# A change to a kernel

A Trainium2 kernel in raw Bass for eight cores. Each change is traced through the code before it is run; then its result is given, and at the end why.

## The inputs

From the reference program:

~~~python
kernel_name = 'mk_recurrent_d1_jaxref_1024_bcd5c4'
~~~

The reference program's inputs, by name, type and shape, before any split over the cores:

~~~text
L0_attn_x: float32 [2, 8192, 1024]
L0_attn_ln_w: float32 [1024]
L0_attn_ln_b: float32 [1024]
L0_attn_A_log: float32 [1024, 16]
L0_attn_B_mat: float32 [1024, 16]
L0_attn_C_mat: float32 [1024, 16]
L0_attn_D_vec: float32 [1024]
L0_attn_out_w: float32 [1024, 1024]
L0_attn_out_b: float32 [1024]
L0_attn_ln2_w: float32 [1024]
L0_attn_ln2_b: float32 [1024]
L0_attn_ffn1_w: float32 [4096, 1024]
L0_attn_ffn1_b: float32 [4096]
L0_attn_ffn2_w: float32 [1024, 4096]
L0_attn_ffn2_b: float32 [1024]
L0_ffn_Wr: float32 [1024, 8]
L0_ffn_rb: float32 [8]
L0_ffn_W1: float32 [8, 1024, 2048]
L0_ffn_W2: float32 [8, 2048, 1024]
L0_ffn_W3: float32 [8, 1024, 2048]
L0_ffn_Ws1: float32 [1024, 2048]
L0_ffn_Ws2: float32 [2048, 1024]
L0_ffn_Ws3: float32 [1024, 2048]
~~~

## The kernel

This version passes the check below. Parts that the changes do not touch are left out, as marked.

~~~python
import numpy as np
import contextlib
import concourse.bass as bass
import concourse.mybir as mybir
from concourse.bass_utils import run_bass_kernel_spmd
from concourse.bass_core_rust import IndirectOffsetOnAxis
F32 = mybir.dt.float32
I32 = mybir.dt.int32
AF = mybir.ActivationFunctionType
OP = mybir.AluOpType
AX = mybir.AxisListType
D = 1024
DG = 8
# ... lines 14 to 17 left out
TOWN = 2048
# ... lines 19 to 29 left out
ITEMS = [("S", g) for g in range(8)]
# ... lines 31 to 33 left out
NI = len(ITEMS)
NB_OF = [8 if k == "M" else 16 for k, _ in ITEMS]
NT_OF = [1 if k == "M" else 2 for k, _ in ITEMS]
FIRST = [sum(NB_OF[:i]) for i in range(NI + 1)]
NBLOCKS = FIRST[NI]
EVN = [sum(NT_OF[:i]) for i in range(NI + 1)]
LANDN = [[sum(1 for j in range(8, i) if NT_OF[j] > t) for i in range(NI + 1)] for t in range(2)]
SMALLN = [sum(n for n, (k, _) in zip(NB_OF[:i], ITEMS) if k == "M") for i in range(NI + 1)]
def transpose_order():
    for it in range(NI):
# ... lines 44 to 51 left out
def ap(handle, offset, pattern):
    return bass.AP(handle, offset, pattern)
def blocks_per_q(it):
    return NB_OF[it] // 4
def last_block(Q):
    it, q = divmod(Q, 4)
    return FIRST[it] + (q + 1) * blocks_per_q(it)
def last_unit(Q):
    return 2 * Q + 2
def unit_of(b):
    it = max(i for i in range(NI) if FIRST[i] <= b)
# ... lines 63 to 65 left out
def side_group(it, i):
    if it + 1 >= NI:
# ... lines 68 to 79 left out
class Chain:
    def __init__(self, sem):
        self.sem = sem
        self.n = 0
    def up(self):
        self.n += 1
        return self.sem
def build_program():
    nc = bass.Bass("TRN2", target_bir_lowering=False)
    def inp(name, shape):
        return nc.dram_tensor(name, shape, F32, kind="ExternalInput")
    dx = inp("x", [TOWN, D])
    dxp = inp("xp", [PRE, D])
    dxT = inp("xT", [D, PRE + TOWN])
# ... lines 94 to 113 left out
    dxn = nc.dram_tensor("xn_d", [TOWN, D], F32)
    drc = nc.dram_tensor("rc_d", [2, PRE + TOWN], F32)
    dsh = nc.dram_tensor("sh_d", [TOWN, D], F32)
    deo = nc.dram_tensor("eo_d", [EOROWS, D], F32)
    dyT = nc.dram_tensor("yT_d", [D, TOWN], F32)
    dxl = nc.dram_tensor("xl_d", [D, PRE + TOWN], F32)
    dout = nc.dram_tensor("out", [TOWN, D], F32, kind="ExternalOutput")
    with contextlib.ExitStack() as ES:
# ... lines 122 to 135 left out
        SC = sbuf("SC", 9216)
# ... lines 137 to 139 left out
        PW = {n: sbuf("P%d" % n, 128) for n in (384, 768, 1536, 3072)}
        Dsb, lnw_c, lnb_c, lnbm = sbuf("Dsb", 8), sbuf("lnw_c", 8), sbuf("lnb_c", 8), sbuf("lnbm", 24)
        ln2w_c, ln2b_c, ffn1b_c = sbuf("ln2w_c", 8), sbuf("ln2b_c", 8), sbuf("ffn1b_c", 32)
        rb_r, mask_r, wr = sbuf("rb_r", 8), sbuf("mask_r", 3), sbuf("wr", 64)
        epsc = sbuf("epsc", 1)
        mv, r1, sq, tv = sbuf("mv", 128), sbuf("r1", 64), sbuf("sq", 64), sbuf("tv", 64)
        nm, bnb = sbuf("nm", 2), sbuf("bnb", 24)
        RCc, RCt = sbuf("RCc", 128), sbuf("RCt", 128)
        LG, SE, M1, M2, MS = (sbuf(n, 128) for n in ("LG", "SE", "M1", "M2", "MS"))
        T1 = sbuf("T1", 128)
        mx, mn, SM = sbuf("mx", 32), sbuf("mn", 32), sbuf("SM", 160)
        WX, WS = sbuf("WX", 32), sbuf("WS", 16)
        PF, BL = sbuf("PF", 32), sbuf("BL", 32)
        PI, WT, TOK = sbuf("PI", 32, I32), sbuf("WT", 92, I32), sbuf("TOK", NBLK, I32)
        PS = ES.enter_context(nc.psum_tensor("PS", [128, 4096], F32))
        def bank(i, lo=0, n=512):
            return PS[:, i * 512 + lo:i * 512 + lo + n]
        def sem(name):
            return ES.enter_context(nc.semaphore(name))
        cst = sem("cst")
        wsA, wsB, wsC = ([sem("ws%s%d" % (c, i)) for i in range(2)] for c in "ABC")
        h_pe, o1_pe, o_pe, sl_r, g_r, t_pe, gt_r = (
            sem(n) for n in ("h_pe", "o1_pe", "o_pe", "sl_r", "g_r", "t_pe", "gt_r"))
# ... lines 163 to 169 stand in the diff
        px_ld, pst_r = [sem("px_ld%d" % i) for i in range(4)], sem("pst_r")
        rv_r, rs_r, rc_r, rct_r, rc_st = (sem(n) for n in ("rv_r", "rs_r", "rc_r", "rct_r", "rc_st"))
        lg_pe, lg_ev, rk_ev, m_r, rk_pe, oh_r, tk_pe, tok_r, wt_r = (
            sem(n) for n in ("lg_pe", "lg_ev", "rk_ev", "m_r", "rk_pe", "oh_r", "tk_pe", "tok_r", "wt_r"))
        wd_r, we_r = sem("wd_r"), sem("we_r")
        land = [sem("land0"), sem("land1")]
        nx_ld, nrc_ld = [sem("nx_ld%d" % i) for i in range(4)], [sem("nrc_ld%d" % i) for i in range(2)]
        nrm_p, nrm_c, nrm_st = sem("nrm_p"), sem("nrm_c"), [sem("nrm_st%d" % i) for i in range(4)]
        xp_ld, pf_done = sem("xp_ld"), sem("pf_done")
# ... lines 179 to 185 stand in the diff
            sem(n) for n in ("t1_pe", "t1_ev", "f1_pe", "gl_r", "f2a_pe", "f2_pe"))
        sf_r, tf3_r, tf4_r = sem("sf_r"), sem("tf3_r"), sem("tf4_r")
        x1b_r, s_ev, c21_r = sem("x1b_r"), sem("s_ev"), sem("c21_r")
        sh_ld, oi = [sem("sh_ld0"), sem("sh_ld1")], sem("oi")
        e1_ld, e2_ld = sem("e1_ld"), sem("e2_ld")
        cmb_r, gs_r, out_r, oc = sem("cmb_r"), sem("gs_r"), sem("out_r"), [sem("oc%d" % i) for i in range(4)]
        NCST = 16 * 15
        WA = [w * UNIT for w in range(2)]
        WB = [(2 + w) * UNIT for w in range(2)]
        WC = [(4 + w) * UNIT for w in range(2)]
        YT, XN1, SH, F2B = 0, 2048, 4096, 6144
        OWN, OWY = 7168, 8192
        NRC = 8192
        ydone_at, normed_at = {}, {}
        def own_x(k):
            ch, dg = divmod(k, DG)
# ... lines 202 to 207 stand in the diff
            for dst, src in ((triu, dtriu), (ones, dones), (ccol, dcol)):
                sp.dma_start(dst[:, :], src.ap()).then_inc(cst, 16)
            for dst, src, n in ((crow, drow, 246), (rb_r, drb, 8), (mask_r, dmask, 3)):
                sp.dma_start(dst[:, :], ap(src, 0, [[0, 128], [1, n]])).then_inc(cst, 16)
            for dst, src in ((Dsb, dD), (lnw_c, dlnw), (lnb_c, dlnb), (ln2w_c, dln2w), (ln2b_c, dln2b)):
                sp.dma_start(dst[:, :], ap(src, 0, [[1, 128], [128, DG]]),
                             allow_slow_non_contiguous=True).then_inc(cst, 16)
            sp.dma_start(ffn1b_c[:, :], ap(dffn1b, 0, [[1, 128], [128, 32]]),
                         allow_slow_non_contiguous=True).then_inc(cst, 16)
            for t in range(NPT):
                if t >= 4:
                    sp.wait_ge(pst_r, t - 3)
                else:
                    sp.wait_ge(cb_r, 1)
                    sp.wait_ge(asig_r, 1)
                o = (t % 4) * 1024
                sp.dma_start(SC[:, o:o + 1024], ap(dxp, t * 128 * D, [[D, 128], [1, D]])).then_inc(px_ld[t % 4], 16)
            def norm_x(c):
                if c >= 4:
                    sp.wait_ge(nrm_st[c % 4], 16 * (c // 4))
                x = (c % 4) * 2048
                sp.dma_start(SC[:, x:x + 2048],
                             ap(dxT, c * 256, [[PRE + TOWN, 128], [128 * (PRE + TOWN), DG], [1, 256]])
                             ).then_inc(nx_ld[c % 4], 16)
            def norm_rc(c):
                if c >= 2:
                    sp.wait_ge(nrm_p, c - 1)
                r = NRC + (c % 2) * 512
                sp.dma_start(SC[:, r:r + 512],
                             ap(drc, c * 256, [[0, 128], [PRE + TOWN, 2], [1, 256]])).then_inc(nrc_ld[c % 2], 16)
            def norm(lo, hi, rc_rows):
                for c in range(lo, lo + 4):
                    norm_x(c)
                sp.wait_ge(rc_st, rc_rows)
# ... lines 242 to 245 left out
                for k in range(4):
                    sp.wait_ge(nrm_st[k], 16 * ((hi - 1 - k) // 4 + 1))
            sp.wait_ge(pst_r, NPT)
            norm(0, 24, 32)
            for dg in range(DG):
                if dg > 0:
                    sp.wait_ge(pf_done, dg)
                sp.dma_start(SC[:, 0:PRE],
                             ap(dxl, dg * 128 * (PRE + TOWN), [[PRE + TOWN, 128], [1, PRE]])).then_inc(xp_ld, 16)
            sp.wait_ge(pf_done, DG)
            norm(24, 32, 64)
            for k in range(2):
                sp.dma_start(SC[:, OWN + k * 512:OWN + (k + 1) * 512], own_x(k)).then_inc(ox_ld[k], 16)
            for k in range(4):
                sp.dma_start(ap(dout, k * 512 * D, [[4 * D, 128], [1, 4 * D]]),
                             ap(dx, k * 512 * D, [[4 * D, 128], [1, 4 * D]])).then_inc(oi, 16)
            for G8 in range(8):
                for q in range(8):
                    QF = G8 * 8 + q
                    w = QF % 2
                    if QF < 2:
                        sp.wait_ge(h_pe, last_block(4 * NI - 2 + QF))
                        sp.dma_start(RING[:, WB[w]:WB[w] + UNIT],
                                     ap(doutw, w * 128 * UNIT, [[UNIT, 128], [1, UNIT]])).then_inc(wo_ld[w], 16)
                    else:
                        sp.wait_ge(f1_pe, (QF - 1) * 2)
                    sp.dma_start(RING[:, WA[w]:WA[w] + UNIT],
                                 ap(dffn1, q * 128 * UNIT, [[UNIT, 128], [1, UNIT]])).then_inc(w1_ld[w], 16)
                    if QF < 2:
                        sp.wait_ge(o_pe, last_unit(4 * NI - 2 + QF))
                    else:
                        sp.wait_ge(f2_pe, (QF - 1) * 2)
                    sp.dma_start(RING[:, WC[w]:WC[w] + UNIT],
                                 ap(dffn2, q * 128 * UNIT, [[UNIT, 128], [1, UNIT]])).then_inc(w2_ld[w], 16)
        def prog_pe(pe):
# ... lines 281 to 299 left out
            def side(it, i):
# ... lines 301 to 307 left out
                if p is not None:
# ... lines 309 to 311 left out
                    for t in range(2):
                        for kc in range(DG):
                            o = kc * 256 + t * 128
                            mm = pe.matmul(bank(7, t * 8, 8), XG[p % 2][:, o:o + 128], wr[:, kc * 8:kc * 8 + 8],
                                           start=(kc == 0), stop=(kc == DG - 1))
# ... lines 317 to 353 left out
            def small_out(it, i):
                Q = it * 4 + i // 2
                w = WC[Q % 2]
                n = SMALLN[it] + i + 1
                if i % 2 == 0:
                    pe.wait_ge(wsC[Q % 2], 16 * (Q // 2 + 1))
# ... lines 360 to 362 left out
                for hc in range(2):
                    for dh in range(2):
                        o = w + (i % 2 * 2 + hc) * 1024 + dh * 512
                        g = GT0 + (n % 2) * 256 + hc * 128
                        mm = pe.matmul(bank(dh), SG[:, g:g + 128], RING[:, o:o + 512],
# ... lines 368 to 378 left out
            def second_products(it, p):
                n = big_before(it) * 8 + p
                b = FIRST[it] + 2 * p
                Q = it * 4 + p // 2
                w = WC[Q % 2] + (p % 2) * 2048
                pe.wait_ge(wsC[Q % 2], 16 * (Q // 2 + 1))
# ... lines 385 to 405 left out
            for it in range(NI):
# ... lines 407 to 410 left out
                for i in range(NB_OF[it]):
                    b = FIRST[it] + i
                    Q = it * 4 + i // bq
                    if i % bq == 0:
                        pe.wait_ge(wsA[Q % 2], 16 * (Q // 2 + 1))
# ... lines 416 to 420 left out
                    for k13, base in ((0, WA[Q % 2]), (1, WB[Q % 2])):
                        if k13 == 1:
# ... lines 423 to 426 left out
                            if i % bq == 0:
                                pe.wait_ge(wsB[Q % 2], 16 * (Q // 2 + 1))
                        for kc in range(DG):
                            if small:
                                o = base + kc * 512 + (i % 2) * 256
                                mm = pe.matmul(bank(7, k13 * 256, 256), xg[:, kc * 256:kc * 256 + 128],
                                               RING[:, o:o + 256], start=(kc == 0), stop=(kc == DG - 1))
                            else:
                                o = base + kc * 512 + (i % 4) * 128
                                mm = pe.matmul(bank(7, k13 * 256, 256), RING[:, o:o + 128],
                                               xg[:, kc * 256:kc * 256 + 256], start=(kc == 0), stop=(kc == DG - 1))
                    mm.then_inc(h_pe, 1)
                    if i == 0:
                        if after_small:
                            small_out(it - 1, 7)
                        elif it > 0:
                            products(first_products(it - 1, 7), o1_pe, it, i)
                            products(second_products(it - 1, 7), o_pe, NI, 0)
                    elif small:
                        side(it, i)
                        small_out(it, i - 1)
                    elif i >= 2 and i % 2 == 0:
                        products(first_products(it, i // 2 - 1), o1_pe, it, i)
                    elif i >= 2:
                        products(second_products(it, i // 2 - 1), o_pe, it, i)
            products(first_products(NI - 1, 7), o1_pe, NI, 0)
# ... lines 453 to 466 stand in the diff
            def x1_transposes(g, j, bk):
                pe.wait_ge(xn1_r, 2 * g + 2)
                for k in range(2):
                    for t in range(2):
                        o = XN1 + t * 1024 + (2 * j + k) * 128
# ... lines 472 to 478 stand in the diff
            def ffn_products(P, g, p):
                QF = P // 2
                q = P % 16
                pe.wait_ge(sf_r, P + 1)
                pe.wait_ge(tf3_r, P + 1)
                if q == 0 and P > 0:
                    pe.wait_ge(s_ev, P // 16)
                for k in range(3):
                    mm = pe.matmul(bank(4 + k), SS[:, k * 128:k * 128 + 128], TB[:, k * 512:k * 512 + 512],
                                   start=(q == 0), stop=(q == 15))
                mm.then_inc(f2a_pe, 1)
                if g is not None:
                    pe.wait_ge(gl_r, 2 * (g * 16 + p) + 2)
                    ffn_side(g, p)
                w = WC[QF % 2] + (P % 2) * 2048
                pe.wait_ge(w2_ld[QF % 2], 16 * (QF // 2 + 1))
                g1, g2 = G[(2 * P) % 4], G[(2 * P + 1) % 4]
                pe.matmul(bank(0), g1[:, 0:128], RING[:, w:w + 512], start=(q == 0), stop=(q == 15))
                pe.matmul(bank(1), g2[:, 0:128], RING[:, w + 1024:w + 1536], start=(q == 0), stop=(q == 15))
                o = 384 + (P % 2) * 128
                pe.matmul(bank(2), SS[:, o:o + 128], RING[:, w + 1536:w + 2048], start=(q == 0), stop=(q == 15))
                pe.wait_ge(tf4_r, P + 1)
                mm = pe.matmul(bank(3), g2[:, 128:256], TB[:, 1536:2048], start=(q == 0), stop=(q == 15))
                mm.then_inc(f2_pe, 1)
# ... lines 503 to 511 stand in the diff
                    QF = P // 2
                    if p % 2 == 0:
                        pe.wait_ge(w1_ld[QF % 2], 16 * (QF // 2 + 1))
                    if p == 0:
# ... lines 516 to 522 stand in the diff
                    for k in range(2):
                        for kc in range(DG):
                            o = WA[QF % 2] + kc * 512 + ((2 * p + k) % 4) * 128
# ... lines 526 to 531 stand in the diff
        def prog_dve(v):
            dc = Chain(dv)
            def bc(t, off, w, dims):
                return ap(t, off, [[w, 128]] + dims)
            def tile_stats(buf, o, base, col, sem_):
                v.bn_stats(bnb[:, base:base + 6], buf[:, o:o + 512]).then_inc(dc.up(), 1)
                v.bn_stats(bnb[:, base + 6:base + 12], buf[:, o + 512:o + 1024]).then_inc(dc.up(), 1)
                v.wait_ge(dv, dc.n)
                v.bn_aggr(mv[:, 2 * col:2 * col + 2], bnb[:, base:base + 12]).then_inc(sem_, 1)
            def pair_stats(p):
                v.wait_ge(xo_ld[p % 2], 32 * (p // 2 + 1))
                for t in range(2):
                    tile_stats(LAND, ((p % 2) * 2 + t) * 1024, 12 * t, NPT + 2 * p + t, var_r)
            def pair_norm(p):
                c = NPT + 2 * p
                v.wait_ge(std_r, p + 1)
                v.reciprocal(r1[:, c:c + 2], sq[:, c:c + 2]).then_inc(dc.up(), 1)
                v.wait_ge(var_r, 2 * p + 2)
                v.wait_ge(dv, dc.n)
                v.scalar_tensor_tensor(nm[:, :], bc(mv, 2 * c, 128, [[2, 2]]), -1.0, r1[:, c:c + 2],
                                       OP.mult, OP.mult).then_inc(dc.up(), 1)
                v.wait_ge(dv, dc.n)
                for t in range(2):
                    o = ((p % 2) * 2 + t) * 1024
# ... lines 556 to 559 left out
            def scan_constants():
# ... lines 561 to 563 left out
                v.tensor_tensor(CB[:, :], SC[:, 128:256], SC[:, 256:384], OP.mult).then_inc(cb_r, 1)
                v.wait_ge(asig_r, 1)
# ... lines 566 to 580 left out
            def pre_stats(t):
                v.wait_ge(px_ld[t % 4], 16 * (t // 4 + 1))
                tile_stats(SC, (t % 4) * 1024, 12 * (t % 2), t, pst_r)
# ... lines 584 to 588 left out
            def rc_cols(lo, hi, dst):
                n = hi - lo
                v.reciprocal(tv[:, lo:hi], sq[:, lo:hi]).then_inc(dc.up(), 1)
# ... lines 592 to 596 left out
            def scan_steps():
                def norm_piece(c):
                    x3 = bc(SC, (c % 4) * 2048, 9216, [[256, DG], [1, 256]])
# ... lines 600 to 602 left out
                    v.tensor_tensor(x3, x3, bc(SC, r, 9216, [[0, DG], [1, 256]]), OP.mult).then_inc(dc.up(), 1)
                    v.wait_ge(dv, dc.n)
                    v.tensor_tensor(x3, x3, bc(SC, r + 256, 9216, [[0, DG], [1, 256]]), OP.add).then_inc(nrm_p, 1)
# ... lines 606 to 612 left out
                for dg in range(DG):
# ... lines 614 to 616 left out
                    for n in range(NST):
                        l = dg * NST + n
                        T = 6144
                        lo, hi = SC[:, 0:3072], SC[:, 3072:6144]
                        for m in (3072, 1536, 768, 384):
                            if m == 3072:
                                yield 3.4
                                if n == 0:
                                    v.wait_ge(xp_ld, 16 * (dg + 1))
# ... lines 626 to 629 left out
                            v.scalar_tensor_tensor(SC[:, T:T + m], lo, PW[m][:, l:l + 1], hi,
                                                   OP.mult, OP.add).then_inc(dc.up(), 1)
                            v.wait_ge(dv, dc.n)
                            lo, hi = SC[:, T:T + m // 2], SC[:, T + m // 2:T + m]
                        v.tensor_tensor_scan(SC[:, T + 384:T + 768], bc(Asig, l, 128, [[0, 384]]), SC[:, T:T + 384],
# ... lines 635 to 637 left out
                        v.tensor_copy(H0[:, l:l + 1], SC[:, T + 767:T + 768]).then_inc(pf_done if last else dc.up(), 1)
                        if last:
                            v.wait_ge(pf_done, dg + 1)
# ... lines 641 to 652 left out
                for k in range(4 * DG):
                    dg = k % DG
                    x = SC[:, OWN + (k % 2) * 512:OWN + (k % 2) * 512 + 512]
                    y = SC[:, OWY + (k % 2) * 512:OWY + (k % 2) * 512 + 512]
# ... lines 657 to 660 left out
                    v.tensor_scalar(y, x, Dsb[:, dg:dg + 1], None, OP.mult).then_inc(dc.up(), 1)
                    v.wait_ge(dv, dc.n)
                    for n in range(NST):
                        l = dg * NST + n
# ... lines 665 to 881 left out
            for it in range(NI):
                small = ITEMS[it][0] == "M"
                for i in range(NB_OF[it]):
# ... lines 885 to 911 left out
                    if it == 2:
                        if i == 11:
                            v.wait_ge(rs_r, 1)
                            v.reciprocal(r1[:, 0:NPT], sq[:, 0:NPT]).then_inc(dc.up(), 1)
# ... lines 916 to 962 left out
            item_out(NI - 1)
            def x1_half(g, t, dh, bk):
                j = (g % 2) * 2 + t
                o = j * 1024 + dh * 512
                if dh == 0:
                    v.wait_ge(x1_ld[j], 16 * (g // 2 + 1))
                    if g == 0 and t == 0:
                        v.wait_ge(ob_ld, 16)
                v.tensor_tensor(LAND[:, o:o + 512], LAND[:, o:o + 512], SG[:, dh * 512:dh * 512 + 512],
                                OP.add).then_inc(dc.up(), 1)
                v.wait_ge(dv, dc.n)
                v.wait_ge(op_pe, 4 * g + 2 * t + dh + 1)
                v.tensor_tensor(LAND[:, o:o + 512], LAND[:, o:o + 512], bank(bk), OP.add).then_inc(x1_r, 1)
                if dh == 1:
                    v.wait_ge(x1_r, 4 * g + 2 * t + 2)
                    tile_stats(LAND, j * 1024, 12 * t, t, var2_r)
            def x1_norm(g):
                v.wait_ge(std2_r, g + 1)
                v.reciprocal(r1[:, 0:2], sq[:, 0:2]).then_inc(dc.up(), 1)
# ... lines 982 to 988 left out
                for t in range(2):
                    o = ((g % 2) * 2 + t) * 1024
                    v.tensor_scalar(SC[:, XN1 + t * 1024:XN1 + (t + 1) * 1024], LAND[:, o:o + 1024],
                                    r1[:, t:t + 1], nm[:, t:t + 1], OP.mult, OP.add).then_inc(xn1_r, 1)
                v.wait_ge(xn1_r, 2 * g + 2)
                if g == 0:
                    v.wait_ge(f2b_ld, 16)
                for t in range(2):
                    o = ((g % 2) * 2 + t) * 1024
                    v.tensor_tensor(LAND[:, o:o + 1024], LAND[:, o:o + 1024], SC[:, F2B:F2B + 1024],
                                    OP.add).then_inc(x1b_r, 1)
            def combine(g, t):
                tl = 2 * g + t
                o = SH + t * 1024
                v.wait_ge(sh_ld[t], 16 * (g + 1))
                v.wait_ge(e1_ld, 16 * (tl + 1))
                v.scalar_tensor_tensor(SC[:, o:o + 1024], EV[:, 0:1024], WX[:, tl:tl + 1], SC[:, o:o + 1024],
                                       OP.mult, OP.add).then_inc(dc.up(), 1)
                v.wait_ge(dv, dc.n)
                v.wait_ge(e2_ld, 16 * (tl + 1))
                v.scalar_tensor_tensor(SC[:, o:o + 1024], EV[:, 1024:2048], WX[:, NT + tl:NT + tl + 1],
                                       SC[:, o:o + 1024], OP.mult, OP.add).then_inc(cmb_r, 1)
            def group_out(g):
                v.wait_ge(f2_pe, 16 * (g + 1))
                if g < 7:
                    v.wait_ge(t1_pe, 4 * (g + 2))
                q = [SC[:, XN1 + k * 512:XN1 + k * 512 + 512] for k in range(4)]
                quarters(q[0], q[1], q[2], q[3], c21_r, s_ev)
                v.wait_ge(c21_r, g + 1)
                v.wait_ge(s_ev, g + 1)
            def finish(g):
                v.wait_ge(x1b_r, 2 * g + 2)
                v.wait_ge(gs_r, 2 * g + 2)
                for t in range(2):
                    o = ((g % 2) * 2 + t) * 1024
                    x = LAND[:, o:o + 1024]
                    v.tensor_tensor(x, x, SC[:, XN1 + t * 1024:XN1 + (t + 1) * 1024], OP.add).then_inc(dc.up(), 1)
                    v.wait_ge(dv, dc.n)
                    v.tensor_tensor(x, x, SC[:, SH + t * 1024:SH + (t + 1) * 1024], OP.mult).then_inc(out_r, 1)
            for t in range(2):
# ... lines 1029 to 1034 stand in the diff
                    P = g * 16 + p
                    v.wait_ge(gl_r, 2 * P + 2)
                    if P == 0:
                        v.wait_ge(o1_pe, npair)
                        v.wait_ge(o_pe, 8 * NI)
                    else:
                        v.wait_ge(f2a_pe, P)
                        if P > 1:
                            v.wait_ge(f2_pe, P - 1)
                    sums(2 * P, P, sf_r)
                    if g > 0 and p == 0:
# ... lines 1046 to 1052 stand in the diff
                    if p == 11:
                        combine(g, 0)
                    if p == 14:
                        combine(g, 1)
                    scan_some(8.0, NBLOCKS + P)
            group_out(7)
            finish(7)
        def prog_act(s):
            def load_pair(p):
                if p >= 2:
                    s.wait_ge(tr_pe, TR[("x", p - 2, 1, 1)])
                    s.wait_ge(xn_st, 32 * (p - 1))
                for t in range(2):
                    o = ((p % 2) * 2 + t) * 1024
                    s.dma_start(LAND[:, o:o + 1024],
                                ap(dx, (2 * p + t) * 128 * D, [[D, 128], [1, D]])).then_inc(xo_ld[p % 2], 16)
            def store_pair(p):
                for t in range(2):
                    o = ((p % 2) * 2 + t) * 1024
                    s.wait_ge(xn_r, 2 * p + t + 1)
                    s.dma_start(ap(dxn, (2 * p + t) * 128 * D, [[D, 128], [1, D]]),
                                LAND[:, o:o + 1024]).then_inc(xn_st, 16)
            def pair_sqrt(p):
                c = NPT + 2 * p
                s.wait_ge(var_r, 2 * p + 2)
                s.activation(sq[:, c:c + 2], ap(mv, 2 * c + 1, [[128, 128], [2, 2]]), AF.Sqrt,
                             bias=epsc[:, 0:1]).then_inc(std_r, 1)
# ... lines 1080 to 1102 left out
                        dst = ap(deo, (SMALL0 + sl * 128) * D, [[D, 128], [1, D]])
                    s.dma_start(dst, EV[:, t * 1024:(t + 1) * 1024]).then_inc(ev_st[t], 16)
            def norm_out(c):
                x = (c % 4) * 2048
                s.wait_ge(nrm_p, c + 1)
                for dg in range(DG):
                    o = x + dg * 256
                    bias = lnbm[:, (c // 8) * 8 + dg:(c // 8) * 8 + dg + 1] if c < 24 else lnb_c[:, dg:dg + 1]
                    s.activation(SC[:, o:o + 256], SC[:, o:o + 256], AF.Identity, bias=bias,
                                 scale=lnw_c[:, dg:dg + 1]).then_inc(nrm_c, 1)
                s.wait_ge(nrm_c, 8 * (c + 1))
                s.dma_start(ap(dxl, c * 256, [[PRE + TOWN, 128], [128 * (PRE + TOWN), DG], [1, 256]]),
                            SC[:, x:x + 2048]).then_inc(nrm_st[c % 4], 16)
            def scan_out(k):
                ch, dg = divmod(k, DG)
                y = SC[:, OWY + (k % 2) * 512:OWY + (k % 2) * 512 + 512]
                s.wait_ge(y_done, k + 1)
                if k + 2 < 4 * DG:
                    s.dma_start(SC[:, OWN + (k % 2) * 512:OWN + (k % 2) * 512 + 512],
                                own_x(k + 2)).then_inc(ox_ld[k % 2], 16)
                s.activation(y, y, AF.Silu).then_inc(ys_r, 1)
                s.wait_ge(ys_r, k + 1)
                s.dma_start(ap(dyT, dg * 128 * TOWN + ch * 512, [[TOWN, 128], [1, 512]]), y).then_inc(yst[k % 2], 16)
# ... lines 1126 to 1131 stand in the diff
                for hf in range(2):
                    evict_group(("x", 0, t, hf), 2 * t + hf)
            for it in range(NI):
                small = ITEMS[it][0] == "M"
                after_small = it > 0 and ITEMS[it - 1][0] == "M"
                for i in range(NB_OF[it]):
                    b = FIRST[it] + i
                    if (small and i > 0) or (after_small and i == 0):
                        im, jm = (it, i - 1) if small and i > 0 else (it - 1, 7)
                        n = SMALLN[im] + jm + 1
                        s.wait_ge(t_pe, n)
                        if n > 2:
                            s.wait_ge(o_pe, im * 8 + jm - 1 if jm >= 2 else (im - 3) * 8 + 7 + jm)
                        o = GT0 + (n % 2) * 256
                        s.activation(SG[:, o:o + 256], bank(5, 0, 256), AF.Copy).then_inc(gt_r, 1)
                    s.wait_ge(h_pe, b + 1)
                    if b >= 2:
                        s.wait_ge(g_r, b - 1)
                    s.activation(SL[b % 2], bank(7, 256, 256), AF.Silu).then_inc(sl_r, 1)
                    if i == 0 and it > 0:
                        evict_item(it - 1)
                        if ITEMS[it - 1][0] == "M":
                            store_item(it - 1)
# ... lines 1155 to 1166 left out
                    if side_rc(it, i) is not None:
# ... lines 1168 to 1174 left out
                        s.dma_start(ap(drc, o + PRE + TOWN, [[128, n], [1, 128]]),
# ... lines 1176 to 1184 left out
                    if (it, i) == (0, 6):
                        s.wait_ge(cst, NCST)
                        s.activation(Asig[:, :], SC[:, 0:128], AF.Sigmoid).then_inc(asig_r, 1)
                    if it == 2:
                        if i == 10:
                            s.wait_ge(pst_r, NPT)
                            s.activation(sq[:, 0:NPT], ap(mv, 1, [[128, 128], [2, NPT]]), AF.Sqrt,
                                         bias=epsc[:, 0:1]).then_inc(rs_r, 1)
                        if i == 12:
                            s.wait_ge(rv_r, 1)
                            s.activation(sq[:, 0:NPT], tv[:, 0:NPT], AF.Sqrt, bias=epsc[:, 0:1]).then_inc(rs_r, 1)
                    if (it, i) == (8, 1):
                        s.wait_ge(rv_r, 2)
                        s.activation(sq[:, NPT:64], tv[:, NPT:64], AF.Sqrt, bias=epsc[:, 0:1]).then_inc(rs_r, 1)
                    if (it, i) == (8, 5):
                        s.wait_ge(wd_r, 1)
                        s.activation(WX[:, :], WX[:, :], AF.Exp).then_inc(we_r, 1)
                    for c in normed_at.get(b - 1, []):
                        norm_out(c)
                    for k in ydone_at.get(b - 1, []):
                        scan_out(k)
            for k in ydone_at.get(NBLOCKS - 1, []):
                scan_out(k)
            store_item(NI - 1)
            def x1_sqrt(g):
                s.wait_ge(var2_r, 2 * g + 2)
                s.activation(sq[:, 0:2], ap(mv, 1, [[128, 128], [2, 2]]), AF.Sqrt,
                             bias=epsc[:, 0:1]).then_inc(std2_r, 1)
            def x1_evict(g, j, bk):
                s.wait_ge(t1_pe, 4 * g + j + 1)
                if j == 0 and g > 1:
                    s.wait_ge(f1_pe, 16 * (g - 1))
                for k in range(2):
                    dg = 2 * j + k
                    s.activation(XG[g % 2][:, dg * 256:dg * 256 + 256], bank(bk, k * 256, 256), AF.Identity,
# ... lines 1220 to 1226 stand in the diff
                    s.wait_ge(f1_pe, P + 1)
                    if P >= 2:
                        s.wait_ge(f2_pe, P - 1)
                    else:
                        s.wait_ge(o_pe, 8 * NI)
                    for k in range(2):
                        f = 2 * p + k
                        s.activation(G[f % 4][:, :], bank(7, k * 256, 256), AF.Gelu,
                                     bias=ffn1b_c[:, f:f + 1]).then_inc(gl_r, 1)
                    for k in ydone_at.get(NBLOCKS + P - 1, []) if P > 0 else []:
                        scan_out(k)
                    if g < 7 and p == 10:
                        x1_sqrt(g + 1)
                    if g < 7 and p >= 12:
                        x1_evict(g + 1, p - 12, 7)
                    if p == 15:
                        for t in range(2):
                            o = SH + t * 1024
                            s.wait_ge(cmb_r, 2 * g + t + 1)
                            s.activation(SC[:, o:o + 1024], SC[:, o:o + 1024], AF.Silu).then_inc(gs_r, 1)
        def prog_pool(g):
            pc = Chain(po)
            g.memset(epsc[:, :], EPS).then_inc(eps_r, 1)
# ... lines 1250 to 1267 left out
                                OP.subtract).then_inc(done, 1)
            def pair_sums(Q, k):
                it = Q // 4
                if ITEMS[it][0] == "M":
                    return
                p = (Q % 4) * 2 + k
                n = big_before(it) * 8 + p
                w = WC[Q % 2] + k * 2048
                g.wait_ge(wsC[Q % 2], 16 * (Q // 2 + 1))
                if n > 0:
                    g.wait_ge(o1_pe, n)
                sums3(w, t3_r)
                if n > 0:
                    jt, jp = (it, p - 1) if p else ([j for j in range(it) if ITEMS[j][0] != "M"][-1], 7)
                    g.wait_ge(o_pe, jt * 8 + jp + 1)
                g.wait_ge(t3_r, n + 1)
                sum4(w, t4_r)
            for it in range(NI):
                kind, sl = ITEMS[it]
                if it == 8:
                    g.wait_ge(wt_r, 1)
                for q in range(4):
                    Q = it * 4 + q
# ... lines 1291 to 1296 stand in the diff
                    unit(WB[w], dWs3, dW3, it, q, wsB[w])
                    if Q >= 1:
                        pair_sums(Q - 1, 0)
                    if Q >= 2:
                        g.wait_ge(o_pe, last_unit(Q - 2))
                    unit(WC[w], dWs2, dW2, it, q, wsC[w])
                    if Q >= 1:
                        pair_sums(Q - 1, 1)
                    if it >= 7 and it + 1 < NI and q == (3 if it == 7 else 2):
                        nk, nsl = ITEMS[it + 1]
                        if it == 7:
                            g.wait_ge(tok_r, 1)
                            g.wait_ge(xn_st, 16 * NT)
                        for t in range(NT_OF[it + 1]):
                            prev = [j for j in range(8, it + 1) if NT_OF[j] > t]
                            if prev:
                                g.wait_ge(tr_pe, TR[("x", prev[-1], t, 1)])
                            c = 2 * nsl + t if nk == "B" else 2 * NBIG + nsl
# ... lines 1315 to 1334 stand in the diff
                        g.wait_ge(oc[j], 16 * (k // 2))
                    g.dma_start(LAND[:, j * 1024:(j + 1) * 1024], rows(dxn, 2 * k + t)).then_inc(x1_ld[j], 16)
            def store_out(k):
                for t in range(2):
                    j = (k % 2) * 2 + t
                    g.wait_ge(out_r, 2 * k + t + 1)
                    g.dma_start(rows(dout, 2 * k + t), LAND[:, j * 1024:(j + 1) * 1024],
                                accum_op=OP.add).then_inc(oc[j], 16)
            def expert_rows(tl):
                if tl > 0:
                    g.wait_ge(cmb_r, tl)
                else:
                    for tt in range(2):
                        g.wait_ge(ev_st[tt], 16 * sum(1 for n in NT_OF if n > tt))
                for kk, e_ld in ((0, e1_ld), (1, e2_ld)):
                    g.indirect_dma_start(EV[:, kk * 1024:(kk + 1) * 1024], None, ap(deo, 0, [[D, EOROWS], [1, D]]),
# ... lines 1351 to 1356 stand in the diff
            g.wait_ge(o_pe, 8 * NI)
            g.dma_start(SG[:, :], ap(doutb, 0, [[0, 128], [1, D]])).then_inc(ob_ld, 16)
            for k in range(8):
                for p in range(16):
                    P = k * 16 + p
                    QF = P // 2
                    w = WC[QF % 2] + (P % 2) * 2048
                    g.wait_ge(w2_ld[QF % 2], 16 * (QF // 2 + 1))
                    if P > 0:
                        g.wait_ge(f2a_pe, P)
                    sums3(w, tf3_r)
                    if P > 0:
                        g.wait_ge(f2_pe, P)
                    g.wait_ge(tf3_r, P + 1)
                    sum4(w, tf4_r)
# ... lines 1372 to 1379 stand in the diff
                        expert_rows(2 * k)
                    if p == 12:
                        expert_rows(2 * k + 1)
            store_out(7)
            for j in range(4):
                g.wait_ge(oc[j], 16 * 4)
        block = ES.enter_context(nc.Block())
        block.sync(prog_sync)
        block.tensor(prog_pe)
        block.vector(prog_dve)
        block.scalar(prog_act)
        block.gpsimd(prog_pool)
    return nc
def kernel(**inputs):
    f = np.float32
    def arr(name):
        return np.asarray(inputs[name], dtype=f)
    x = np.ascontiguousarray(arr("L0_attn_x"))
    B, S, _ = x.shape
    per = S // 4
    def in_units(w):
        i, o = w.shape
        return np.ascontiguousarray(w.reshape(i // 128, 128, o // 512, 512).transpose(2, 1, 0, 3)).reshape(-1, UNIT)
# ... lines 1403 to 1458 left out
~~~

## The check

Each version is built for the chip and then run in the instruction-level simulator with its race detector on. The run must end, and the outputs must be finite and agree with the reference within bounds. A version can fail by a data race, a semaphore race, a deadlock, NaN or inf, wrong values, a read of memory that it has not written, or a refusal by the build. The simulator fills memory that was never written with NaN and refuses most reads of bytes that still belong to an earlier tile. The race detector takes semaphore waits and drains, with what follows from them, as order. Queue order serves between TensorE's matmuls and transposes, except in the row-tile case below; on another engine it does not order a compute instruction's write after an earlier compute instruction's read, whatever the distance. It also counts as data races, when nothing orders them, two engines on one PSUM bank and 32-partition quadrant, reads included; two matmuls from different row tiles of one tiling mode into one bank and quadrant; and two Pool instructions in which different Q7 cores both read or both write the same 16 partitions, the cores being counted from each operand's start partition. A wait on an engine's compute instruction covers its earlier compute instructions. Most reads of SBUF or PSUM bytes last written under another tensor's name are refused, padding included.

## Change 1, to the kernel above

~~~diff
--- before.py
+++ after.py
@@ -163,7 +163,7 @@
         s_r, t3_r, t4_r, p6_r = sem("s_r"), sem("t3_r"), sem("t4_r"), sem("p6_r")
         ev_r, ev_st = sem("ev_r"), [sem("ev_st0"), sem("ev_st1")]
         tr_pe, tr_ev = sem("tr_pe"), sem("tr_ev")
-        cb_r, eps_r, asig_r = sem("cb_r"), sem("eps_r"), sem("asig_r")
+        cb_r, eps_r, asig_r, sq0_r = sem("cb_r"), sem("eps_r"), sem("asig_r"), sem("sq0_r")
         dv, po = sem("dv"), sem("po")
         id_ld, wr_ld, xo_ld = sem("id_ld"), sem("wr_ld"), [sem("xo_ld0"), sem("xo_ld1")]
         var_r, std_r, xn_r, xn_st = sem("var_r"), sem("std_r"), sem("xn_r"), sem("xn_st")
@@ -179,7 +179,7 @@
         ox_ld = [sem("ox_ld0"), sem("ox_ld1")]
         y_done, ys_r, yst = sem("y_done"), sem("ys_r"), [sem("yst0"), sem("yst1")]
         w1_ld, w2_ld, wo_ld = ([sem("w%s_ld%d" % (c, i)) for i in range(2)] for c in "12o")
-        yt_ld, x1_ld, f2b_ld = sem("yt_ld"), [sem("x1_ld%d" % i) for i in range(4)], sem("f2b_ld")
+        yt_ld, x1_ld, f2b_ld = [sem("yt_ld0"), sem("yt_ld1")], [sem("x1_ld%d" % i) for i in range(4)], sem("f2b_ld")
         ob_ld = sem("ob_ld")
         op_pe, x1_r, var2_r, std2_r, xn1_r = (sem(n) for n in ("op_pe", "x1_r", "var2_r", "std2_r", "xn1_r"))
         t1_pe, t1_ev, f1_pe, gl_r, f2a_pe, f2_pe = (
@@ -202,6 +202,7 @@
             return ap(dxl, dg * 128 * (PRE + TOWN) + PRE + ch * 512, [[PRE + TOWN, 128], [1, 512]])
         def prog_sync(sp):
             sp.dma_start(ident[:, :], dident.ap()).then_inc(id_ld, 16)
+            sp.wait_ge(xo_ld[0], 32)
             sp.dma_start(wr[:, :], ap(dWr, 0, [[NEXP, 128], [NEXP * 128, DG], [1, NEXP]])).then_inc(wr_ld, 16)
             for dst, src in ((SC[:, 0:128], dAlog), (SC[:, 128:256], dB), (SC[:, 256:384], dC)):
                 sp.dma_start(dst, ap(src, 0, [[NST, 128], [NST * 128, DG], [1, NST]])).then_inc(cst, 16)
@@ -453,14 +454,15 @@
             products(second_products(NI - 1, 7), o_pe, NI, 0)
             def outproj(g, t, dh, bk):
                 if t == 0 and dh == 0:
-                    pe.wait_ge(yt_ld, 16 * (g + 1))
+                    pe.wait_ge(yt_ld[g % 2], 16 * (g // 2 + 1))
                     if g == 0:
                         for w in range(2):
                             pe.wait_ge(wo_ld[w], 16)
                         pe.wait_ge(ev_r, EVN[NI])
+                yt = SH if g == 1 else YT
                 for dg in range(DG):
                     o = WB[dg // 4] + (dg % 4) * 1024 + dh * 512
-                    y = YT + dg * 256 + t * 128
+                    y = yt + dg * 256 + t * 128
                     mm = pe.matmul(bank(bk), SC[:, y:y + 128], RING[:, o:o + 512],
                                    start=(dg == 0), stop=(dg == DG - 1))
                 mm.then_inc(op_pe, 1)
@@ -472,7 +474,7 @@
                         mm = pe.transpose(bank(bk, k * 256 + t * 128, 128), SC[:, o:o + 128], ident[:, :])
                 mm.then_inc(t1_pe, 1)
             def ffn_side(g, p):
-                if g < 7 and 6 <= p < 10:
+                if 1 <= g < 7 and 6 <= p < 10:
                     outproj(g + 1, (p - 6) // 2, p % 2, 7)
                 if g < 7 and p >= 12:
                     x1_transposes(g + 1, p - 12, 7)
@@ -503,9 +505,14 @@
             for t in range(2):
                 for dh in range(2):
                     outproj(0, t, dh, t * 2 + dh)
+            outproj(1, 0, 0, 4)
+            outproj(1, 0, 1, 5)
+            for j in range(4):
+                x1_transposes(0, j, j)
+            outproj(1, 1, 0, 6)
+            pe.wait_ge(t1_ev, 2)
+            outproj(1, 1, 1, 0)
             pe.wait_ge(g_r, NBLOCKS)
-            for j in range(4):
-                x1_transposes(0, j, 4 + j)
             for g in range(8):
                 for p in range(16):
                     P = g * 16 + p
@@ -516,7 +523,7 @@
                         pe.wait_ge(t1_ev, 8 * (g + 1))
                     if P >= 1:
                         pe.wait_ge(gl_r, 2 * P)
-                    if g < 7 and 7 <= p < 11:
+                    if 1 <= g < 7 and 7 <= p < 11:
                         pe.wait_ge(x1_r, 4 * (g + 1) + p - 6)
                     if g < 7 and p >= 13:
                         pe.wait_ge(t1_ev, 8 * (g + 1) + 2 * (p - 12))
@@ -526,6 +533,8 @@
                             mm = pe.matmul(bank(7, k * 256, 256), RING[:, o:o + 128],
                                            XG[g % 2][:, kc * 256:kc * 256 + 256], start=(kc == 0), stop=(kc == DG - 1))
                     mm.then_inc(f1_pe, 1)
+                    if P == 1:
+                        pe.wait_ge(x1_r, 8)
                     if P >= 1:
                         ffn_products(P - 1, g, p)
             ffn_products(127, None, 0)
@@ -1029,6 +1038,9 @@
                 for dh in range(2):
                     x1_half(0, t, dh, t * 2 + dh)
             x1_norm(0)
+            for t in range(2):
+                for dh in range(2):
+                    x1_half(1, t, dh, (4, 5, 6, 0)[t * 2 + dh])
             npair = big_before(NI) * 8
             for g in range(8):
                 for p in range(16):
@@ -1046,7 +1058,7 @@
                         group_out(g - 1)
                     if g > 0 and p == 1:
                         finish(g - 1)
-                    if g < 7 and 6 <= p < 10:
+                    if 1 <= g < 7 and 6 <= p < 10:
                         x1_half(g + 1, (p - 6) // 2, p % 2, 7)
                     if g < 7 and p == 10:
                         x1_norm(g + 1)
@@ -1126,6 +1138,8 @@
             load_pair(0)
             load_pair(1)
             s.wait_ge(eps_r, 1)
+            s.activation(sq[:, 0:1], epsc[:, :], AF.Sqrt).then_inc(sq0_r, 1)
+            s.wait_ge(sq0_r, 1)
             pair_sqrt(0)
             store_pair(0)
             for t in range(2):
@@ -1220,7 +1234,7 @@
                                  bias=ln2b_c[:, dg:dg + 1], scale=ln2w_c[:, dg:dg + 1]).then_inc(t1_ev, 1)
             x1_sqrt(0)
             for j in range(4):
-                x1_evict(0, j, 4 + j)
+                x1_evict(0, j, j)
             for g in range(8):
                 for p in range(16):
                     P = g * 16 + p
@@ -1291,6 +1305,8 @@
                     w = Q % 2
                     if Q >= 2:
                         g.wait_ge(h_pe, last_block(Q - 2))
+                    if Q == 0:
+                        g.wait_ge(xo_ld[0], 32)
                     unit(WA[w], dWs1, dW1, it, q, wsA[w])
                     if Q == 0:
                         g.wait_ge(var_r, 1)
@@ -1315,20 +1331,19 @@
                             g.indirect_dma_start(LAND[:, t * 1024:(t + 1) * 1024], None,
                                                  ap(dxn, 0, [[D, TOWN], [1, D]]),
                                                  IndirectOffsetOnAxis(ap=TOK[:, c:c + 1], axis=0)).then_inc(land[t], 16)
-            pair_sums(4 * NI - 1, 0)
-            pair_sums(4 * NI - 1, 1)
             def rows(t_, tile):
                 return ap(t_, tile * 128 * D, [[D, 128], [1, D]])
             def early_loads(k):
                 for i in range(2):
                     g.wait_ge(yst[i], 16 * 4 * (k // 2 + 1))
-                if k == 0:
+                if k < 2:
                     g.wait_ge(tr_pe, len(TR))
                     g.wait_ge(tk_pe, 1)
                 else:
                     g.wait_ge(op_pe, 4 * k)
-                g.dma_start(SC[:, YT:YT + 2048],
-                            ap(dyT, k * 256, [[TOWN, 128], [128 * TOWN, DG], [1, 256]])).then_inc(yt_ld, 16)
+                yt = SH if k == 1 else YT
+                g.dma_start(SC[:, yt:yt + 2048],
+                            ap(dyT, k * 256, [[TOWN, 128], [128 * TOWN, DG], [1, 256]])).then_inc(yt_ld[k % 2], 16)
                 for t in range(2):
                     j = (k % 2) * 2 + t
                     if k >= 2:
@@ -1351,6 +1366,9 @@
                                          IndirectOffsetOnAxis(ap=PI[:, kk * NT + tl:kk * NT + tl + 1], axis=0)
                                          ).then_inc(e_ld, 16)
             early_loads(0)
+            early_loads(1)
+            pair_sums(4 * NI - 1, 0)
+            pair_sums(4 * NI - 1, 1)
             g.wait_ge(oi, 16 * 4)
             g.dma_start(SC[:, F2B:F2B + 1024], ap(dffn2b, 0, [[0, 128], [1, D]])).then_inc(f2b_ld, 16)
             g.wait_ge(g_r, NBLOCKS)
@@ -1372,8 +1390,10 @@
                     if k > 0 and p == 3:
                         store_out(k - 1)
                     if p == 4:
-                        if k < 7:
+                        if 1 <= k < 7:
                             early_loads(k + 1)
+                        if k == 0:
+                            g.wait_ge(op_pe, 8)
                         for t in range(2):
                             g.dma_start(SC[:, SH + t * 1024:SH + (t + 1) * 1024], rows(dsh, 2 * k + t)).then_inc(sh_ld[t], 16)
                     if p == 5:
~~~

### Trace

1. The diff, hunk by hunk.
 - New semaphore `sq0_r`.
 - `yt_ld` becomes a list of two.
 - sync waits `xo_ld[0]` 32 before loading `wr`.
 - `outproj` waits `yt_ld[g % 2]` and reads SC at SH when g is 1.
 - `ffn_side` skips outproj in group 0.
 - The PE prologue runs `outproj(1)` into banks 4, 5, 6, 0, puts the transposes of group 0 in banks 0 to 3, and moves the `g_r` wait after them.
 - The PE loop drops the `x1_r` waits of group 0 and adds `x1_r` 8 at P = 1.
 - DVE runs `x1_half(1)` before the loop and skips it in group 0.
 - ACT gets a Sqrt of `epsc` into `sq[:, 0:1]`, and `x1_evict(0, j, j)`.
 - Pool waits `xo_ld[0]` 32 at Q = 0, runs `early_loads(0)` and `(1)` before the last two `pair_sums`, and at k = 0, p = 4 waits `op_pe` 8 before the SH loads.

2. Start-up waits. `load_pair(0)` adds 2 × 16 = 32 to `xo_ld[0]`. The next adds come from `load_pair(2)`, which waits `xn_st` 32, hence after pair 0 landed, so 32 can only mean pair 0. `load_pair(0)` carries no wait of its own for p < 2, so neither sync nor Pool closes a cycle. The list adds one semaphore and `sq0_r` another; the printed declarations come to about 123 of the 256 the Trainium skill gives.

3. The new Sqrt reads `epsc`, written by the Pool memset under `eps_r`, which ACT waits first. It writes `sq[:, 0:1]`; `s.wait_ge(sq0_r, 1)` follows, so the later write of `sq[:, 0:NPT]` is ordered. [128,1] SBUF operands are legal for ScalarE.

4. Who fills SC[4096:6144] for `outproj(1)`? `early_loads(1)` waits `yst[i]` 64. Each chunk of 512 tokens has 8 values of dg, so 4 stores per semaphore, 64. Groups 0 and 1 (columns 0 to 511) lie in chunk 0. The load adds 16 to `yt_ld[1]`, and PE waits `yt_ld[1]` at 16 × (1 // 2 + 1) = 16. Group 2 waits `yt_ld[0]` 32, group 7 waits `yt_ld[1]` 64: loads k = 1, 3, 5, 7 give 64. Counts agree.

5. Is SH free then? Norm pieces covered SC 0 to 8191, but own-token scans start after `norm(24, 32, 64)`; sync issues `ox_ld` after it, and `yst` 64 follows. The scan buffers shown are OWN 7168 and OWY 8192. Temporaries of the scan are left out; but the older code loads SH at P = 4 while `scan_some(8.0, NBLOCKS + P)` still runs, so that range is not shown in use by the scan.

6. LAND[2048:4096] is now loaded before `op_pe` 4. The widened condition `if k < 2` makes it wait all `tr_pe` and `tk_pe`; the pair stores were waited earlier through `xn_st` 16 × NT. x1_half uses j = 2, 3 and waits `x1_ld[j]` 16, filled once by then.

7. Does moving `pair_sums(4 * NI - 1, ...)` deadlock? These supply pairs 6 and 7 of the last item. PE needs pair 6 in `products(first_products(it, 6))` at i = 14, after `h_pe` of block NBLOCKS-2. Until then Pool sits in `early_loads`, waiting transposes (the last item's land before its own blocks), `tk_pe` (before item 8), and chunk 0 of the scan. ACT can reach `ydone_at[NBLOCKS - 3]`, so chunk 0 must end by then. The block budgets of `scan_some` are left out. An estimate: chunk 1 must be stored by `early_loads(2)` at P = 20, which offers about 20 × 8.0 = 160 units. A chunk is 8 × 16 states over 512 columns, several DVE instructions each; at (512+151)/0.96 ns for a two-input instruction (the Trainium skill's VectorE figure), three per state come to about 265 µs. So chunk 1 should start some 100 µs before the blocks end, and chunk 0 ends well before block NBLOCKS-3. Probable, not proven.

8. PSUM prologue. `outproj(0)` waits `ev_r` EVN[NI] and takes banks 0 to 3; `outproj(1, 0, *)` takes 4 and 5. Did the old order lean on `g_r`? The `g_r` of the last block precedes `item_out`, so it never covered its reads of banks 4 to 6; `ev_r` does, two counts per item matching the two signals `quarters` is given in `group_out`. The item body is left out. Transposes into banks 0 to 3 wait `xn1_r` 2, after DVE's four `x1_half(0)` reads. Bank 6 is free likewise. Bank 0 is rewritten by `outproj(1,1,1,0)` after `t1_ev` 2, and `x1_evict(0, 0, 0)` makes exactly two increments, both reads of bank 0.

9. DVE reads banks (4, 5, 6, 0) with t * 2 + dh, waiting `op_pe` 5, 6, 7, 8: the same order as PE issues. PE overwrites 4 to 6 and 0 in `ffn_products(0)` only after `x1_r` 8 at P = 1; banks 1 to 3 after `t1_ev` 8 at P = 0. Bank 7 at P = 0 follows `g_r` NBLOCKS.

10. `tile_stats` for group 1 rewrites `mv` and `bnb`. ACT's read of `mv` is covered by `std2_r` 1, DVE's own by the `xn1_r` 2 wait. `var2_r` reaches 4 early, but `x1_sqrt(0)` waits 2 and the third increment follows `std2_r` 1. `x1_sqrt(1)` at p = 10 reads columns nothing rewrites meanwhile.

11. A cycle through the prologue? DVE `x1_norm(0)` issues `xn1_r` before waiting `f2b_ld`; PE transposes, ACT evicts, PE makes `op_pe` 8, DVE continues. Pool reaches F2B and `ob_ld` after pair_sums, needing only products and `g_r`. No cycle.

12. SH turnover: `rows(dsh, ...)` at k = 0 waits `op_pe` 8, when PE's reads of SH are done. For k = 1, `early_loads(2)` overwrites YT, last read at `op_pe` 4, and waits 8; it also waits `oc[j]` 16 from `store_out(0)` at p = 3. At k = 2 the wait is 12, after group 2. WB stays loaded, since sync fills it only for QF < 2.

13. Group 0 loop: outproj and x1_half are skipped together, transposes of group 1 at p ≥ 12 still follow `x1_norm(1)` at p = 10. In group 1 the wait `x1_r` 8 + p - 6 matches.

14. Every printed access found an ordering line. The riskiest new access is the bank 0 rewrite, closed by `pe.wait_ge(t1_ev, 2)` and then `x1_r` 8. The leftover exposure is a hang if chunk 0 of the scan ends too late (step 7). The forecast is a pass.

Verdict before the run: it passes the check (chance of passing: 77 in 100).

### Result

The version passed the check. It also gave the right result on a Trainium2 chip.

## Why change 1 passed

A near version failed with a semaphore race:

~~~text
SemaphoreRace: PE (I-12256) waits for semaphore $186 yt_ld >= 16, which can be met by Pool (I-32560) (incremented it to 16) and also by Pool (I-32567) (incremented it to 32): on hardware the wait may pass after either.
~~~

From that version to this one:

~~~diff
--- before.py
+++ after.py
@@ -180,5 +180,5 @@
         y_done, ys_r, yst = sem("y_done"), sem("ys_r"), [sem("yst0"), sem("yst1")]
         w1_ld, w2_ld, wo_ld = ([sem("w%s_ld%d" % (c, i)) for i in range(2)] for c in "12o")
-        yt_ld, x1_ld, f2b_ld = sem("yt_ld"), [sem("x1_ld%d" % i) for i in range(4)], sem("f2b_ld")
+        yt_ld, x1_ld, f2b_ld = [sem("yt_ld0"), sem("yt_ld1")], [sem("x1_ld%d" % i) for i in range(4)], sem("f2b_ld")
         ob_ld = sem("ob_ld")
         op_pe, x1_r, var2_r, std2_r, xn1_r = (sem(n) for n in ("op_pe", "x1_r", "var2_r", "std2_r", "xn1_r"))
@@ -455,5 +455,5 @@
             def outproj(g, t, dh, bk):
                 if t == 0 and dh == 0:
-                    pe.wait_ge(yt_ld, 16 * (g + 1))
+                    pe.wait_ge(yt_ld[g % 2], 16 * (g // 2 + 1))
                     if g == 0:
                         for w in range(2):
@@ -1344,5 +1344,5 @@
                 yt = SH if k == 1 else YT
                 g.dma_start(SC[:, yt:yt + 2048],
-                            ap(dyT, k * 256, [[TOWN, 128], [128 * TOWN, DG], [1, 256]])).then_inc(yt_ld, 16)
+                            ap(dyT, k * 256, [[TOWN, 128], [128 * TOWN, DG], [1, 256]])).then_inc(yt_ld[k % 2], 16)
                 for t in range(2):
                     j = (k % 2) * 2 + t
~~~

The riskiest place is the semaphore for the yT loads. `early_loads(0)` and `early_loads(1)` now run back to back on Pool, and the second no longer waits for any `op_pe` count, because `if k < 2` sends it to the `tr_pe` and `tk_pe` waits. So both loads can be in flight at once, each adding 16.

With one `yt_ld`, PE's wait for 16 could be met by either load. The near version's message says this: "PE (I-12256) waits for semaphore $186 yt_ld >= 16", met by Pool I-32560 or by I-32567. The DMA page of the Trainium skill gives the rule: DMAs do not complete in issue order, and two in flight on one semaphore can mix their counts, so each in-flight slot needs its own.

This version increments `yt_ld[k % 2]` and waits `yt_ld[g % 2], 16 * (g // 2 + 1)`. Load 0 alone can bring `yt_ld[0]` to 16, and load 1 alone `yt_ld[1]`. Load 2 adds to `yt_ld[0]` only after `g.wait_ge(op_pe, 4 * k)`, that is 8, which follows PE's wait for load 0. Later loads k wait 4k likewise, after group k - 1's products, so no two adds to one slot are open together.

The bank 0 rewrite is held by `pe.wait_ge(t1_ev, 2)`.

The trace in hindsight. Step 4 touched the deciding lines and its counts are right (16, 16, 32, 64), but it only checked totals. It did not state that loads 0 and 1 are now in flight together and that one semaphore would be ambiguous, which is the near version's failure. Step 14 named the bank 0 rewrite as the riskiest instead; its line does close that.

Two steps are loose in a detail. Step 8's "two counts per item" is too broad: `EVN` sums `NT_OF`, which gives an M item one. Step 11's "needing only products and g_r" leaves out Pool's `g.wait_ge(oi, 16 * 4)`, which the four copies of `dx` into `dout` issued by sync meet. Neither changes the forecast.

Steps 5, 7 and 8 rested on left-out scan, budget and item code; step 7's 265 µs is an estimate. The pass settles that chunk 0 ends in time, that SH is free and that banks 4 to 6 are drained, on the simulated run; the chip run gave the right result.

To carry over. When a change lets a second DMA of a stream start before the consumer has waited for the first, check that the two raise different semaphores, unless the second's increment is ordered after the first's or the wait takes the total of both, and that each slot's next increment is ordered after the wait on its previous count or after the increments which that wait counted.
